# A change to a kernel

A Trainium2 kernel in Tile for eight cores. Each change is traced through the code before it is run; then its result is given, and at the end why.

## The inputs

From the reference program:

~~~python
kernel_name = 'mk_flamingo_gated_d1_seqx_r8_868bf6'
~~~

The reference program's inputs, by name, type and shape, before any split over the cores:

~~~text
x: bfloat16 [4, 256, 256]
ctx_512: bfloat16 [4, 256, 64]
g_xattn: bfloat16 [1]
g_ffn: bfloat16 [1]
L0_xattn_W_k: bfloat16 [64, 64]
L0_xattn_b_k: bfloat16 [64]
L0_xattn_ln_gamma: bfloat16 [256]
L0_xattn_ln_beta: bfloat16 [256]
L0_ffn_router_w: bfloat16 [256, 8]
L0_ffn_w1: bfloat16 [8, 256, 1024]
L0_ffn_w2: bfloat16 [8, 512, 256]
L0_ffn_w_gate: bfloat16 [256, 1024]
L0_ffn_w_up: bfloat16 [256, 1024]
L0_ffn_w_down: bfloat16 [1024, 256]
~~~

## The kernel

This version passes the check below.

~~~python
import concourse.bass as bass
import concourse.tile as tile
from concourse import mybir
from concourse.libnrt import PhysicalAddress, get_dma_mask_from_physical, logical_to_physical_core_id
BF = mybir.dt.bfloat16
F32 = mybir.dt.float32
I32 = mybir.dt.int32
ACT = mybir.ActivationFunctionType
ALU = mybir.AluOpType
AX = mybir.AxisListType
ENG = mybir.EngineType
C = 96
def input_shard_spec():
    batch = ("core_a", "core_b")
    return {
        "x": (batch, None, None),
        "ctx_512": (batch, None, None),
        "L0_ffn_w1": ("hbm", None, None),
        "L0_ffn_w2": ("hbm", None, None),
        "L0_ffn_w_gate": (None, "hbm"),
        "L0_ffn_w_up": (None, "hbm"),
        "L0_ffn_w_down": ("hbm", None),
    }
def kernel(tc, ins, outs):
    nc = tc.nc
    out = outs[0]
    with (
        tc.sbuf_pool(name="cst", bufs=1) as cst,
        tc.sbuf_pool(name="wk", bufs=2) as wk,
        tc.psum_pool(name="ps", bufs=1) as ps,
        tc.manual_schedule(engines={ENG.Activation, ENG.DVE, ENG.PE, ENG.Pool}),
    ):
        V, S, PE, GP = nc.vector, nc.scalar, nc.tensor, nc.gpsimd
        def sbt(name, shape, dt=F32):
            return cst.tile(shape, dt, name=name)
        def pst(tag, shape, dt=F32, bufs=2):
            return ps.tile(shape, dt, tag=tag, name="p" + tag, bufs=bufs)
        ctx_sb = sbt("ctx_sb", [128, 2, 64], BF)
        x_sb = [sbt(f"x_sb{t}", [128, 256], BF) for t in range(2)]
        wk_sb = sbt("wk_sb", [64, 64], BF)
        gam = sbt("gam", [128, 256], BF)
        bet = sbt("bet", [128, 256], BF)
        rw = sbt("rw", [128, 2, 8], BF)
        gx = sbt("gx", [128, 1], BF)
        gf = sbt("gf", [128, 1], BF)
        wg = sbt("wg", [128, 2, 512], BF)
        wu = sbt("wu", [128, 2, 512], BF)
        wd = sbt("wd", [128, 4, 256], BF)
        w1 = [sbt(f"w1_{e}", [128, 2, 1024], BF) for e in range(4)]
        w2 = [sbt(f"w2_{e}", [128, 4, 256], BF) for e in range(4)]
        nc.sync.dma_start(out=ctx_sb[:], in_=ins["ctx_512"][0].rearrange("(t p) d -> p t d", p=128))
        GP.dma_start(out=wk_sb[:], in_=ins["L0_xattn_W_k"][:, :])
        for t in range(2):
            nc.sync.dma_start(out=x_sb[t][:], in_=ins["x"][0, t * 128:t * 128 + 128, :])
        nc.sync.dma_start(out=gam[:], in_=ins["L0_xattn_ln_gamma"][:].unsqueeze(0).to_broadcast([128, 256]))
        nc.sync.dma_start(out=gx[:], in_=ins["g_xattn"][:].unsqueeze(0).to_broadcast([128, 1]))
        nc.sync.dma_start(out=bet[:], in_=ins["L0_xattn_ln_beta"][:].unsqueeze(0).to_broadcast([128, 256]))
        nc.sync.dma_start(out=gf[:], in_=ins["g_ffn"][:].unsqueeze(0).to_broadcast([128, 1]))
        nc.sync.dma_start(out=wg[:], in_=ins["L0_ffn_w_gate"].rearrange("(k p) f -> p k f", p=128))
        nc.sync.dma_start(out=wu[:], in_=ins["L0_ffn_w_up"].rearrange("(k p) f -> p k f", p=128))
        for e in range(4):
            nc.sync.dma_start(out=w1[e][:], in_=ins["L0_ffn_w1"][e].rearrange("(k p) f -> p k f", p=128))
            nc.sync.dma_start(out=w2[e][:], in_=ins["L0_ffn_w2"][e].rearrange("(k p) f -> p k f", p=128))
            if e == 0:
                nc.sync.dma_start(out=wd[:], in_=ins["L0_ffn_w_down"].rearrange("(k p) f -> p k f", p=128))
        cm = sbt("cm", [128, 128], BF)
        idb = sbt("idb", [128, 128], BF)
        idh = sbt("idh", [128, 128], BF)
        tri = sbt("tri", [128, 128], BF)
        ones = sbt("ones", [128, 512], BF)
        one = ones[:, 0:128]
        iot = sbt("iot", [128, C], BF)
        e5 = sbt("e5", [128, 1])
        V.memset(e5[:], 1e-5)
        S.preload_act_table_set("natural_log_exp_and_others")
        V.memset(idb[:], 0.0)
        V.memset(cm[:], 1.0 / 256)
        GP.affine_select(out=idb[:], in_=idb[:], pattern=[[-1, 128]], base=0, channel_multiplier=1, compare_op=ALU.not_equal, fill=1.0)
        V.memset(ones[:], 1.0)
        V.tensor_scalar(idh[:], idb[:], 0.5, None, ALU.mult)
        par = GP.partition_id() % 2
        GP.dma_start(out=rw[:, :, 0:4], in_=ins["L0_ffn_router_w"][:, bass.ds(par * 4, 4)].rearrange("(k p) e -> p k e", p=128))
        GP.dma_start(out=rw[:, :, 4:8], in_=ins["L0_ffn_router_w"][:, bass.ds(4 - par * 4, 4)].rearrange("(k p) e -> p k e", p=128))
        GP.affine_select(out=tri[:], in_=one, pattern=[[1, 128]], base=0, channel_multiplier=-1, compare_op=ALU.is_gt, fill=0.0)
        GP.iota(iot[:], pattern=[[1, C]], base=0, channel_multiplier=0, allow_small_or_imprecise_dtypes=True)
        def pair(name, w, dt=F32):
            return sbt(name, [128, 2, w], dt)
        s6, mv, cx, nm1, xc = pair("s6", 6), pair("mv", 2), pair("cx", 1), pair("nm1", 1), pair("xc", 256)
        sq, v, lv, q = pair("sq", 256, BF), pair("v", 1), pair("lv", 1), pair("q", 1)
        L, nm, ex, sm = pair("L", 256), pair("nm", 1), pair("ex", 256, BF), pair("sm", 1)
        rs, rt, x1c, lx = pair("rs", 1), pair("rt", 1), pair("x1c", 256, BF), pair("lx", 8)
        hn = [sbt(f"hn{t}", [128, 256], BF) for t in range(2)]
        v2, r2 = pair("v2", 1), pair("r2", 1)
        drt, eT = pair("drt", 128, BF), [sbt(f"eT{t}", [128, 2, 128], BF) for t in range(2)]
        l, m8, mk, mb, pm = pair("l", 8), pair("m8", 8), pair("mk", 4, BF), pair("mb", 4), pair("pm", 4, BF)
        av, dl, th, mh, g2 = pair("av", 1), pair("dl", 4), pair("th", 4), pair("mh", 4), pair("g2", 4, BF)
        hT = sbt("hT", [128, 2, 256], BF)
        xT = sbt("xT", [128, 2, 256], BF)
        cT = sbt("cT", [64, 256], BF)
        cc_sb = sbt("cc_sb", [128, 2, 64], BF)
        G = sbt("G", [64, 64], BF)
        M1 = sbt("M1", [64, 256], BF)
        Mg = sbt("Mg", [64, 256], BF)
        uT = [sbt(f"uT{t}", [64, 128], BF) for t in range(2)]
        cs = sbt("cs", [128, 8])
        eg, eg1, er, tgx, tgf = (sbt(n, [128, 1]) for n in ("eg", "eg1", "er", "tgx", "tgf"))
        ci = sbt("ci", [1, 1], I32)
        cf = sbt("cf", [1, 1])
        part = [sbt(f"part{t}", [128, 256], BF) for t in range(2)]
        every = sbt("every", [128, 4, 512], BF)
        o_sb = sbt("o_sb", [128, 1, 512], BF)
        op = [ps.tile([128, 256], F32, name=f"op{t}") for t in range(2)]
        def warm(n, w=512):
            for _ in range(n):
                PE.matmul(dmy[:, 0:w], lhsT=one, rhs=ones[:, 0:w], start=True, stop=True, skip_group_check=True)
        pmn = pst("u", [128, 65])
        for k in range(2):
            PE.matmul(pmn[:, 0:64], lhsT=cm[:], rhs=ctx_sb[:, k, :], start=(k == 0), stop=(k == 1))
        for k in range(2):
            PE.matmul(pmn[0:64, 64:65], lhsT=ctx_sb[:, k, :], rhs=cm[:, 0:1], start=(k == 0), stop=(k == 1))
        pcT = pst("g", [64, 256], BF)
        for k in range(2):
            PE.transpose(pcT[:, k * 128:k * 128 + 128], ctx_sb[:, k, :], idb[:])
        V.tensor_tensor(cc_sb[:], ctx_sb[:], pmn[:, 0:64].unsqueeze(1).to_broadcast([128, 2, 64]), ALU.subtract)
        V.tensor_scalar(cT[:], pcT[:], pmn[0:64, 64:65], None, ALU.subtract)
        px = [pst("s", [128, 2, 128], BF) for t in range(2)]
        for t in range(2):
            for k in range(2):
                PE.transpose(px[t][:, k, :], x_sb[t][:, k * 128:k * 128 + 128], idb[:])
            S.copy(xT[:, :, t * 128:t * 128 + 128], px[t][:])
            if t == 0:
                pG = pst("g", [64, 64])
                PE.matmul(pG[:], lhsT=wk_sb[:], rhs=wk_sb[:], start=True, stop=True)
                V.tensor_copy(G[:], pG[:])
            V.bn_stats(s6[:, t, :], x_sb[t][:])
        pu = [pst("u", [64, 128]) for t in range(2)]
        pM = pst("g", [64, 256])
        def u_T(t):
            for k in range(2):
                PE.matmul(pu[t][:], lhsT=cc_sb[:, k, :], rhs=xT[:, k, t * 128:t * 128 + 128], start=(k == 0), stop=(k == 1))
            V.tensor_copy(uT[t][:], pu[t][:])
        PE.matmul(pM[:], lhsT=G[:], rhs=cT[:], start=True, stop=True)
        u_T(0)
        S.copy(M1[:], pM[:])
        for t in range(2):
            V.bn_aggr(mv[:, t, :], s6[:, t, :])
        V.tensor_scalar(cx[:], mv[:, :, 1:2], 1e-5, 256e-6, ALU.add, ALU.mult)
        V.tensor_tensor(Mg[:], pM[:], gam[0:64, :], ALU.mult)
        S.activation(eg[:], gx[:], ACT.Exp, scale=2.0)
        sM = [pst("s", [128, 256]) for t in range(2)]
        sG = pst("g", [128, 2, 256])
        PE.matmul(sM[0][:], lhsT=uT[0][:], rhs=M1[:], start=True, stop=True)
        u_T(1)
        PE.matmul(sG[:, 0, :], lhsT=uT[0][:], rhs=Mg[:], start=True, stop=True)
        PE.matmul(sM[1][:], lhsT=uT[1][:], rhs=M1[:], start=True, stop=True)
        PE.matmul(sG[:, 1, :], lhsT=uT[1][:], rhs=Mg[:], start=True, stop=True)
        dmy = pst("u", [128, 512])
        for t in range(2):
            S.activation(sq[:, t, :], sM[t][:], ACT.Square, scale=1.0 / 16, accum_out=v[:, t, :])
            S.activation(lv[:, t, :], v[:, t, :], ACT.Ln, bias=cx[:, t, :])
            S.activation(q[:, t, :], lv[:, t, :], ACT.Exp, scale=-0.5)
        V.tensor_scalar(eg1[:], eg[:], 1.0, None, ALU.add)
        V.reciprocal(er[:], eg1[:])
        V.tensor_scalar(tgx[:], er[:], -2.0, 1.0, ALU.mult, ALU.add)
        V.scalar_tensor_tensor(nm1[:], tgx[:].unsqueeze(1).to_broadcast([128, 2, 1]), -1.0 / 256, mv[:, :, 0:1], ALU.mult, ALU.subtract)
        for t in range(2):
            GP.tensor_scalar(xc[:, t, :], x_sb[t][:], nm1[:, t, :], 1.0, ALU.add, ALU.mult)
        for t in range(2):
            PE.matmul(op[t][:], lhsT=idh[:], rhs=x_sb[t][:], start=True, stop=False, skip_group_check=True)
        warm(1)
        plg = pst("s", [128, 64])
        for k in range(2):
            PE.matmul(plg[:, 0:8], lhsT=one, rhs=rw[:, k, :], start=(k == 0), stop=(k == 1))
        for t in range(2):
            for k in range(2):
                PE.matmul(plg[:, 8 + 8 * t:16 + 8 * t], lhsT=xT[:, k, t * 128:t * 128 + 128], rhs=rw[:, k, :], start=(k == 0), stop=(k == 1))
        warm(3)
        for t in range(2):
            V.scalar_tensor_tensor(L[:, t, :], sG[:, t, :], q[:, t, :], bet[:], ALU.mult, ALU.add)
            if t == 1:
                V.tensor_copy(cs[:], plg[:, 0:8])
            V.tensor_reduce(nm[:, t, :], L[:, t, :], axis=AX.X, op=ALU.max, negate=True)
            S.activation(ex[:, t, :], L[:, t, :], ACT.Exp, bias=nm[:, t, :], accum_out=sm[:, t, :])
        warm(1, 256)
        peT = [pst("g", [128, 2, 128], BF) for t in range(2)]
        for t in range(2):
            for k in range(2):
                PE.transpose(peT[t][:, k, :], ex[:, t, k * 128:k * 128 + 128], idb[:])
            warm(1)
            S.copy(eT[t][:], peT[t][:]) if t == 0 else None
        for t in range(2):
            V.reciprocal(rs[:, t, :], sm[:, t, :])
            V.scalar_tensor_tensor(lx[:, t, :], cs[:], nm1[:, t, :], plg[:, 8 + 8 * t:16 + 8 * t], ALU.mult, ALU.add)
            V.tensor_tensor(rt[:, t, :], tgx[:], rs[:, t, :], ALU.mult)
            V.scalar_tensor_tensor(x1c[:, t, :], ex[:, t, :], rt[:, t, :], xc[:, t, :], ALU.mult, ALU.add)
            S.activation(sq[:, t, :], x1c[:, t, :], ACT.Square, scale=1.0 / 16, accum_out=v2[:, t, :])
            S.activation(lv[:, t, :], v2[:, t, :], ACT.Ln, bias=e5[:])
            S.activation(r2[:, t, :], lv[:, t, :], ACT.Exp, scale=-0.5)
        V.tensor_copy(eT[1][:], peT[1][:])
        def ex_rw(t):
            for k in range(2):
                PE.matmul(plg[:, 24 + 8 * t:32 + 8 * t], lhsT=eT[t][:, k, :], rhs=rw[:, k, :], start=(k == 0), stop=(k == 1))
        ex_rw(0)
        ph = [pst("s", [128, 2, 128], BF) for t in range(1)] * 2
        ph = [ph[0], pst("g", [128, 2, 128], BF)]
        def h_n(t):
            GP.tensor_scalar(drt[:, t, :], idh[:], 0.0, rt[:, t, :], ALU.add, ALU.mult)
            V.tensor_scalar(hn[t][:], x1c[:, t, :], r2[:, t, :], None, ALU.mult)
        def h_T(t):
            for k in range(2):
                PE.transpose(ph[t][:, k, :], hn[t][:, k * 128:k * 128 + 128], idb[:])
            (S.copy if t == 0 else V.tensor_copy)(hT[:, :, t * 128:t * 128 + 128], ph[t][:])
        h_n(0)
        ex_rw(1)
        for t in range(2):
            V.scalar_tensor_tensor(l[:, t, :], plg[:, 24 + 8 * t:32 + 8 * t], rt[:, t, :], lx[:, t, :], ALU.mult, ALU.add)
        h_T(0)
        h_n(1)
        for t in range(2):
            V.max(m8[:, t, :], l[:, t, :])
            PE.matmul(op[t][:], lhsT=drt[:, t, :], rhs=ex[:, t, :], start=False, stop=False, skip_group_check=True)
        V.tensor_tensor(mk[:], l[:, :, 0:4], m8[:, :, 1:2].to_broadcast([128, 2, 4]), ALU.is_ge)
        V.tensor_scalar(mb[:], mk[:], -512.0, 512.0, ALU.mult, ALU.add)
        S.preload_act_table_set("silu_and_others")
        sel = [sbt(f"sel{t}", [128, 4, C], BF) for t in range(2)]
        selg = [sbt(f"selg{t}", [128, 4, C], BF) for t in range(2)]
        hs = sbt("hs", [128, 2, 4 * C], BF)
        st = [sbt(f"st{t}", [C, 4, 128], BF) for t in range(2)]
        bc = [128, 4, C]
        def select(eng, t, io):
            return eng.tensor_tensor(sel[t][:], io[:].unsqueeze(1).to_broadcast(bc), pm[:, t, :].unsqueeze(2).to_broadcast(bc), ALU.is_equal)
        def weigh(eng, t):
            return eng.tensor_tensor(selg[t][:], sel[t][:], g2[:, t, :].unsqueeze(2).to_broadcast(bc), ALU.mult)
        pgs, pus = [], []
        def shared_up(c, t, half):
            if t == 0 and half == 0:
                pgs.append(pst("g", [128, 2, 256]))
                pus.append(pst("u", [128, 2, 256]))
            pp, w = ((pgs, wg), (pus, wu))[half]
            for f in range(2):
                cc = (c * 2 + f) * 128
                for k in range(2):
                    PE.matmul(pp[c][:, f, t * 128:t * 128 + 128], lhsT=w[:, k, cc:cc + 128], rhs=hT[:, k, t * 128:t * 128 + 128], start=(k == 0), stop=(k == 1))
        def shared_act(c):
            sg = wk.tile([128, 2, 256], BF, name="sg")
            S.activation(sg[:], pgs[c][:], ACT.Silu)
            return sg
        def shared_mul(sg, pu):
            ac = wk.tile([128, 2, 256], BF, name="ac")
            V.scalar_tensor_tensor(ac[:], sg[:], tgf[:], pu[:], ALU.mult, ALU.mult)
            return ac
        def shared_down(c, ac, fs_=(0, 1)):
            for f in fs_:
                for t in range(2):
                    PE.matmul(op[t][:], lhsT=ac[:, f, t * 128:t * 128 + 128], rhs=wd[:, c * 2 + f, :], start=False, stop=False, skip_group_check=True)
        acs = []
        def expert_up(e, hs, pre=None):
            pg = pst("g", [128, 4, C])
            pu = pst("u", [128, 4, C])
            for (pp, o) in ((pg, 0), (pu, 512)):
                for f in range(4):
                    for k in range(2):
                        PE.matmul(pp[:, f, :], lhsT=w1[e][:, k, o + f * 128:o + f * 128 + 128], rhs=hs[:, k, e * C:e * C + C], start=(k == 0), stop=(k == 1))
            sg = wk.tile([128, 4, C], BF, name="esg")
            S.activation(sg[:], pg[:], ACT.Silu)
            if pre:
                acs.append(pre())
            ac = wk.tile([128, 4, C], BF, name="eac")
            V.tensor_tensor(ac[:], sg[:], pu[:], ALU.mult)
            return ac
        def expert_down(e, ac):
            p = pst("s", [C, 256])
            for f in range(4):
                PE.matmul(p[:], lhsT=ac[:, f, :], rhs=w2[e][:, f, :], start=(f == 0), stop=(f == 3))
            y = wk.tile([C, 256], BF, name="y")
            (S.copy if e % 2 == 1 else V.tensor_copy)(y[:], p[:])
            return y
        def scatter(e, y):
            for t in range(2):
                PE.matmul(op[t][:], lhsT=st[t][:, e, :], rhs=y[:], start=False, stop=(e == 3), skip_group_check=True)
        shared_up(0, 0, 0)
        pos = plg[:, 40:48].rearrange("p (t e) -> p t e", t=2)
        cnt = plg[:, 48:52]
        PE.matmul(pos[:, 0, :], lhsT=tri[:], rhs=mk[:, 0, :], start=True, stop=True)
        PE.matmul(pos[:, 1, :], lhsT=one, rhs=mk[:, 0, :], start=True, stop=False)
        PE.matmul(pos[:, 1, :], lhsT=tri[:], rhs=mk[:, 1, :], start=False, stop=True)
        PE.matmul(cnt, lhsT=one, rhs=mk[:, 0, :], start=True, stop=False)
        PE.matmul(cnt, lhsT=one, rhs=mk[:, 1, :], start=False, stop=True)
        V.tensor_tensor(pm[:], mb[:], pos, ALU.add)
        h_T(1)
        select(V, 0, iot)
        V.tensor_reduce(cf[:], cnt[0:1, :], axis=AX.X, op=ALU.max)
        shared_up(0, 0, 1)
        for half in range(2):
            shared_up(1, 0, half)
        select(V, 1, iot)
        for half in range(2):
            shared_up(0, 1, half)
        sg0 = shared_act(0)
        V.tensor_tensor(av[:], m8[:, :, 0:1], m8[:, :, 1:2], ALU.add)
        V.tensor_copy(ci[:], cf[:])
        V.scalar_tensor_tensor(dl[:], av[:].to_broadcast([128, 2, 4]), -0.5, l[:, :, 0:4], ALU.mult, ALU.add)
        S.activation(tgf[:], gf[:], ACT.Tanh)
        for t in range(2):
            S.activation(th[:, t, :], dl[:, t, :], ACT.Tanh, scale=r2[:, t, :])
        pgt = [pst("s", [128, 4 * C]) for k in range(2)]
        for k in range(2):
            for t in range(2):
                PE.matmul(pgt[k][:], lhsT=hn[t][:, k * 128:k * 128 + 128], rhs=sel[t][:].rearrange("p e c -> p (e c)"), start=(t == 0), stop=(t == 1))
        V.tensor_scalar(mh[:], mk[:], 0.5, tgf[:], ALU.mult, ALU.mult)
        V.scalar_tensor_tensor(g2[:], th[:], 1.0, mh[:], ALU.add, ALU.mult)
        for t in range(2):
            weigh(GP, t)
        with tc.collective(replica_groups=[list(range(8))], shared_outs=[every[:]], shared_ins=[p[:] for p in part], sems=4) as cc:
            for half in range(2):
                shared_up(1, 1, half)
            ac0 = shared_mul(sg0, pus[0])
            for k in range(2):
                S.copy(hs[:, k, :], pgt[k][:])
            sg1 = shared_act(1)
            a = [None] * 4
            y = [None] * 4
            a[0] = expert_up(0, hs, pre=lambda: shared_mul(sg1, pus[1]))
            ac1 = acs[0]
            shared_down(0, ac0)
            a[1] = expert_up(1, hs)
            y[0] = expert_down(0, a[0])
            pst_ = pst("s", [C, 8, 128], BF)
            for t in range(2):
                for e in range(4):
                    PE.transpose(pst_[:, 4 * t + e, :], selg[t][:, e, :], idb[:])
            S.copy(st[0][:], pst_[:, 0:4, :])
            V.tensor_copy(st[1][:], pst_[:, 4:8, :])
            a[2] = expert_up(2, hs)
            y[1] = expert_down(1, a[1])
            scatter(0, y[0])
            a[3] = expert_up(3, hs)
            y[2] = expert_down(2, a[2])
            scatter(1, y[1])
            shared_down(1, ac1, (0,))
            y[3] = expert_down(3, a[3])
            shared_down(1, ac1, (1,))
            scatter(2, y[2])
            scatter(3, y[3])
            most = nc.values_load(ci[:], engines=(ENG.PE, ENG.Activation, ENG.DVE), min_val=0, max_val=256)
            fb = tc.alloc_semaphore("overflow")
            fg, fu, fs = pst("g", [128, 512]), pst("u", [128, 512]), pst("s", [128, 512])
            fsb = fs[:].bitcast(BF)
            io, hr = sbt("io", [128, C], BF), sbt("hr", [128, 2, 4 * C], BF)
            fsg, fac, fy = sbt("fsg", [128, 4, C], BF), sbt("fac", [128, 4, C], BF), sbt("fy", [C, 256], BF)
            with tc.If(most > C, preferred_fallthrough_block=False):
                finished = {}
                with tc.tile_critical(name="overflow", done=finished):
                    n = 0
                    def step(eng, *fns):
                        nonlocal n
                        eng.wait_ge(fb, n)
                        for f in fns:
                            i = f()
                        i.then_inc(fb, 1)
                        n += 1
                    for r in range(1, -(-256 // C)):
                        step(V, lambda: V.tensor_scalar(io[:], iot[:], float(r * C), None, ALU.add))
                        step(V, *[lambda t=t: select(V, t, io) for t in range(2)])
                        step(V, *[lambda t=t: weigh(V, t) for t in range(2)])
                        for k in range(2):
                            step(PE, *[lambda t=t: PE.matmul(fs[:, 0:4 * C], lhsT=hn[t][:, k * 128:k * 128 + 128], rhs=sel[t][:].rearrange("p e c -> p (e c)"), start=(t == 0), stop=(t == 1)) for t in range(2)])
                            step(V, lambda: V.tensor_copy(hr[:, k, :], fs[:, 0:4 * C]))
                        for t in range(2):
                            step(PE, *[lambda e=e: PE.transpose(fsb[0:C, e * 128:e * 128 + 128], selg[t][:, e, :], idb[:]) for e in range(4)])
                            step(V, lambda: V.tensor_copy(st[t][:].rearrange("p e c -> p (e c)"), fsb[0:C, 0:512]))
                        for e in range(4):
                            step(PE, *[lambda pp=pp, o=o, f=f, k=k: PE.matmul(pp[:, f * C:f * C + C], lhsT=w1[e][:, k, o + f * 128:o + f * 128 + 128], rhs=hr[:, k, e * C:e * C + C], start=(k == 0), stop=(k == 1)) for (pp, o) in ((fg, 0), (fu, 512)) for f in range(4) for k in range(2)])
                            step(S, lambda: S.activation(fsg[:].rearrange("p f c -> p (f c)"), fg[:, 0:4 * C], ACT.Silu))
                            step(V, lambda: V.tensor_tensor(fac[:].rearrange("p f c -> p (f c)"), fsg[:].rearrange("p f c -> p (f c)"), fu[:, 0:4 * C], ALU.mult))
                            step(PE, *[lambda f=f: PE.matmul(fs[0:C, 0:256], lhsT=fac[:, f, :], rhs=w2[e][:, f, :], start=(f == 0), stop=(f == 3)) for f in range(4)])
                            step(V, lambda: V.tensor_copy(fy[:], fs[0:C, 0:256]))
                            step(PE, *[lambda t=t: PE.matmul(op[t][:], lhsT=st[t][:, e, :], rhs=fy[:], start=False, stop=False, skip_group_check=True) for t in range(2)])
                    finished[(fb, n)] = [io, hr, fsg, fac, fy, fg, fu, fs, *op, *sel, *selg, *st, iot, pm, g2, *hn, idb, *w1, *w2]
            S.copy(part[0][:], op[0][:])
            V.tensor_copy(part[1][:], op[1][:])
            for arm in tc.SwitchCoreId([ENG.Pool, ENG.DVE, ENG.SP], n=256):
                me = int(arm) % 128
                base = arm.logical - arm.logical % 8
                r = arm.logical % 8
                def core(q):
                    return logical_to_physical_core_id(base + q, arm.node_id_4)
                def pnc(q):
                    return PhysicalAddress.from_phys(core(q), node_id=arm.node_id_4).pnc
                def engines(q, to):
                    return bin(get_dma_mask_from_physical(core(q), core(to))).count("1")
                if r == 0:
                    cc.wait_entry_barrier(synchronizes=[every[:]])
                    cc.wait_inc(cc.sems[0], 2 * engines(1, 0), acquire=[every[:, 0, :]])
                    for t in range(2):
                        c0, c1 = t * 256, t * 256 + 256
                        V.tensor_tensor(o_sb[:, 0, c0:c1], part[t][:], every[:, 0, c0:c1], ALU.add)
                    nc.sync.dma_start(out=out[0].rearrange("(t p) d -> p t d", p=128), in_=o_sb[:, 0, :].rearrange("p (t d) -> p t d", t=2))
                    for t in range(2):
                        c0, c1 = t * 256, t * 256 + 256
                        cc.wait_inc(cc.sems[2 + t], sum(engines(q, 0) for q in (2, 4, 6)), acquire=[every[:, 1:4, c0:c1]])
                        nc.sync.dma_start(out=out[1:4, t * 128:t * 128 + 128, :].rearrange("b p d -> p b d"), in_=every[:, 1:4, c0:c1])
                elif r == 1:
                    for t in range(2):
                        cc.remote_dma(every[:, 0, t * 256:t * 256 + 256], part[t][:], remote_sem=cc.sems[0], pid=pnc(0), routing_id=arm.pa.rid,
                                      dma_engine_mask=get_dma_mask_from_physical(me, core(0)))
                elif r % 2:
                    for t in range(2):
                        cc.remote_sem_update(cc.sems[t], pid=pnc(r - 1), routing_id=arm.pa.rid, release_for_reading=[part[t][:]],
                                             dma_engine_mask=get_dma_mask_from_physical(me, core(r - 1)))
                    for t in range(2):
                        cc.wait_inc(cc.sems[2 + t], engines(r - 1, 0), acquire_for_writing=[part[t][:]], block_collective=True)
                else:
                    for t in range(2):
                        cc.wait_inc(cc.sems[t], engines(r + 1, r), acquire=[part[t][:]], block_collective=True)
                        cc.remote_dma_fused([bass.RemoteDMATransfer(
                            srcs=[bass.Src(part[t][:]), bass.Src(part[t][:], pnc=pnc(r + 1), read_sem=cc.sems[2 + t].sem)],
                            dsts=[bass.Dst(every[:, r // 2, t * 256:t * 256 + 256], rid=arm.pa.rid, pnc=pnc(0), write_sem=cc.sems[2 + t].sem)],
                            dma_engine_mask=get_dma_mask_from_physical(me, core(0)), alu_op=bass.HOSTGEN_ALU_ADD)])
~~~

## The check

Each version is built for the chip and then run in the instruction-level simulator with its race detector on. The run must end, and the outputs must be finite and agree with the reference within bounds. A version can fail by a data race, a semaphore race, a deadlock, NaN or inf, wrong values, a read of memory that it has not written, or a refusal by the build. The simulator fills memory that was never written with NaN and refuses most reads of bytes that still belong to an earlier tile. Tile gives a tile its slot at its first write; tiles of one tag take their slots in the order in which the code first writes them, while other ready work may be reordered; a deadlock over slots is found when the kernel is built.

## Change 1, to the kernel above

~~~diff
--- before.py
+++ after.py
@@ -142,29 +142,29 @@
         PE.matmul(pM[:], lhsT=G[:], rhs=cT[:], start=True, stop=True)
         u_T(0)
         S.copy(M1[:], pM[:])
+        S.activation(eg[:], gx[:], ACT.Exp, scale=2.0)
+        sM = [pst("s", [128, 256]) for t in range(2)]
+        sG = [pst("g", [128, 256]) for t in range(2)]
+        u_T(1)
         for t in range(2):
             V.bn_aggr(mv[:, t, :], s6[:, t, :])
         V.tensor_scalar(cx[:], mv[:, :, 1:2], 1e-5, 256e-6, ALU.add, ALU.mult)
         V.tensor_tensor(Mg[:], pM[:], gam[0:64, :], ALU.mult)
-        S.activation(eg[:], gx[:], ACT.Exp, scale=2.0)
-        sM = [pst("s", [128, 256]) for t in range(2)]
-        sG = pst("g", [128, 2, 256])
-        PE.matmul(sM[0][:], lhsT=uT[0][:], rhs=M1[:], start=True, stop=True)
-        u_T(1)
-        PE.matmul(sG[:, 0, :], lhsT=uT[0][:], rhs=Mg[:], start=True, stop=True)
-        PE.matmul(sM[1][:], lhsT=uT[1][:], rhs=M1[:], start=True, stop=True)
-        PE.matmul(sG[:, 1, :], lhsT=uT[1][:], rhs=Mg[:], start=True, stop=True)
+        for t in range(2):
+            PE.matmul(sM[t][:], lhsT=uT[t][:], rhs=M1[:], start=True, stop=True)
+        for t in range(2):
+            PE.matmul(sG[t][:], lhsT=uT[t][:], rhs=Mg[:], start=True, stop=True)
         dmy = pst("u", [128, 512])
-        for t in range(2):
-            S.activation(sq[:, t, :], sM[t][:], ACT.Square, scale=1.0 / 16, accum_out=v[:, t, :])
-            S.activation(lv[:, t, :], v[:, t, :], ACT.Ln, bias=cx[:, t, :])
-            S.activation(q[:, t, :], lv[:, t, :], ACT.Exp, scale=-0.5)
         V.tensor_scalar(eg1[:], eg[:], 1.0, None, ALU.add)
         V.reciprocal(er[:], eg1[:])
         V.tensor_scalar(tgx[:], er[:], -2.0, 1.0, ALU.mult, ALU.add)
         V.scalar_tensor_tensor(nm1[:], tgx[:].unsqueeze(1).to_broadcast([128, 2, 1]), -1.0 / 256, mv[:, :, 0:1], ALU.mult, ALU.subtract)
         for t in range(2):
             GP.tensor_scalar(xc[:, t, :], x_sb[t][:], nm1[:, t, :], 1.0, ALU.add, ALU.mult)
+        for t in range(2):
+            S.activation(sq[:, t, :], sM[t][:], ACT.Square, scale=1.0 / 16, accum_out=v[:, t, :])
+            S.activation(lv[:, t, :], v[:, t, :], ACT.Ln, bias=cx[:, t, :])
+            S.activation(q[:, t, :], lv[:, t, :], ACT.Exp, scale=-0.5)
         for t in range(2):
             PE.matmul(op[t][:], lhsT=idh[:], rhs=x_sb[t][:], start=True, stop=False, skip_group_check=True)
         warm(1)
@@ -174,9 +174,9 @@
         for t in range(2):
             for k in range(2):
                 PE.matmul(plg[:, 8 + 8 * t:16 + 8 * t], lhsT=xT[:, k, t * 128:t * 128 + 128], rhs=rw[:, k, :], start=(k == 0), stop=(k == 1))
-        warm(3)
-        for t in range(2):
-            V.scalar_tensor_tensor(L[:, t, :], sG[:, t, :], q[:, t, :], bet[:], ALU.mult, ALU.add)
+        warm(2)
+        for t in range(2):
+            V.scalar_tensor_tensor(L[:, t, :], sG[t][:], q[:, t, :], bet[:], ALU.mult, ALU.add)
             if t == 1:
                 V.tensor_copy(cs[:], plg[:, 0:8])
             V.tensor_reduce(nm[:, t, :], L[:, t, :], axis=AX.X, op=ALU.max, negate=True)
@@ -201,15 +201,14 @@
             for k in range(2):
                 PE.matmul(plg[:, 24 + 8 * t:32 + 8 * t], lhsT=eT[t][:, k, :], rhs=rw[:, k, :], start=(k == 0), stop=(k == 1))
         ex_rw(0)
-        ph = [pst("s", [128, 2, 128], BF) for t in range(1)] * 2
-        ph = [ph[0], pst("g", [128, 2, 128], BF)]
+        ph = pst("s", [128, 2, 2, 128], BF)
         def h_n(t):
             GP.tensor_scalar(drt[:, t, :], idh[:], 0.0, rt[:, t, :], ALU.add, ALU.mult)
             V.tensor_scalar(hn[t][:], x1c[:, t, :], r2[:, t, :], None, ALU.mult)
         def h_T(t):
             for k in range(2):
-                PE.transpose(ph[t][:, k, :], hn[t][:, k * 128:k * 128 + 128], idb[:])
-            (S.copy if t == 0 else V.tensor_copy)(hT[:, :, t * 128:t * 128 + 128], ph[t][:])
+                PE.transpose(ph[:, t, k, :], hn[t][:, k * 128:k * 128 + 128], idb[:])
+            V.tensor_copy(hT[:, :, t * 128:t * 128 + 128], ph[:, t, :, :])
         h_n(0)
         ex_rw(1)
         for t in range(2):
@@ -218,8 +217,9 @@
         h_n(1)
         for t in range(2):
             V.max(m8[:, t, :], l[:, t, :])
-            PE.matmul(op[t][:], lhsT=drt[:, t, :], rhs=ex[:, t, :], start=False, stop=False, skip_group_check=True)
+        V.tensor_tensor(av[:], m8[:, :, 0:1], m8[:, :, 1:2], ALU.add)
         V.tensor_tensor(mk[:], l[:, :, 0:4], m8[:, :, 1:2].to_broadcast([128, 2, 4]), ALU.is_ge)
+        V.scalar_tensor_tensor(dl[:], av[:].to_broadcast([128, 2, 4]), -0.5, l[:, :, 0:4], ALU.mult, ALU.add)
         V.tensor_scalar(mb[:], mk[:], -512.0, 512.0, ALU.mult, ALU.add)
         S.preload_act_table_set("silu_and_others")
         sel = [sbt(f"sel{t}", [128, 4, C], BF) for t in range(2)]
@@ -288,25 +288,23 @@
         PE.matmul(cnt, lhsT=one, rhs=mk[:, 1, :], start=False, stop=True)
         V.tensor_tensor(pm[:], mb[:], pos, ALU.add)
         h_T(1)
+        V.tensor_reduce(cf[:], cnt[0:1, :], axis=AX.X, op=ALU.max)
         select(V, 0, iot)
-        V.tensor_reduce(cf[:], cnt[0:1, :], axis=AX.X, op=ALU.max)
+        select(GP, 1, iot)
         shared_up(0, 0, 1)
         for half in range(2):
             shared_up(1, 0, half)
-        select(V, 1, iot)
+        S.activation(tgf[:], gf[:], ACT.Tanh)
+        for t in range(2):
+            S.activation(th[:, t, :], dl[:, t, :], ACT.Tanh, scale=r2[:, t, :])
         for half in range(2):
             shared_up(0, 1, half)
         sg0 = shared_act(0)
-        V.tensor_tensor(av[:], m8[:, :, 0:1], m8[:, :, 1:2], ALU.add)
-        V.tensor_copy(ci[:], cf[:])
-        V.scalar_tensor_tensor(dl[:], av[:].to_broadcast([128, 2, 4]), -0.5, l[:, :, 0:4], ALU.mult, ALU.add)
-        S.activation(tgf[:], gf[:], ACT.Tanh)
-        for t in range(2):
-            S.activation(th[:, t, :], dl[:, t, :], ACT.Tanh, scale=r2[:, t, :])
         pgt = [pst("s", [128, 4 * C]) for k in range(2)]
         for k in range(2):
             for t in range(2):
                 PE.matmul(pgt[k][:], lhsT=hn[t][:, k * 128:k * 128 + 128], rhs=sel[t][:].rearrange("p e c -> p (e c)"), start=(t == 0), stop=(t == 1))
+        V.tensor_copy(ci[:], cf[:])
         V.tensor_scalar(mh[:], mk[:], 0.5, tgf[:], ALU.mult, ALU.mult)
         V.scalar_tensor_tensor(g2[:], th[:], 1.0, mh[:], ALU.add, ALU.mult)
         for t in range(2):
@@ -314,6 +312,8 @@
         with tc.collective(replica_groups=[list(range(8))], shared_outs=[every[:]], shared_ins=[p[:] for p in part], sems=4) as cc:
             for half in range(2):
                 shared_up(1, 1, half)
+            for t in range(2):
+                PE.matmul(op[t][:], lhsT=drt[:, t, :], rhs=ex[:, t, :], start=False, stop=False, skip_group_check=True)
             ac0 = shared_mul(sg0, pus[0])
             for k in range(2):
                 S.copy(hs[:, k, :], pgt[k][:])
~~~

### Trace

1. Hunks in order.
 - Score block: `u_T(1)` and the `eg` activation move earlier. `sG` becomes two "g" tiles [128, 256] F32. The four score matmuls run sM0, sM1, sG0, sG1. The Square/Ln/Exp loop is written after the `tgx`/`nm1`/`xc` code.
 - L block: `warm(3)` becomes `warm(2)`, and `L` reads `sG[t][:]`.
 - `ph`: one "s" tile [128, 2, 2, 128] BF replaces an "s" tile and a "g" tile. Both `hT` copies are on V.
 - The `drt` matmuls into `op` leave the `m8` loop. `av` and `dl` come earlier.
 - `cf` goes before the selects, `select(GP, 1, iot)` replaces V, the Tanh calls come before `sg0`, and `ci` comes later.
 - The `drt` matmuls return inside the collective, before `shared_down`.

2. PSUM space. Tags u, s and g hold two banks each, and `op0` and `op1` hold one each, so 8 banks in all. Every new tile fits one bank: `sG[t]` takes 1024 bytes, and `ph` takes 2*2*128*2 = 1024 bytes. No tag gains slots.

3. Does tag g still find slots in order? First writes run pcT, pG, pM, sG0, sG1, peT0, peT1, pgs0, pgs1.
 - pM needs pcT gone (`cT` read it). sG0 needs pG gone (`V.tensor_copy(G...)`, which the pM matmul already needs).
 - sG1 needs pM gone. Its readers are `S.copy(M1...)` and `V.tensor_tensor(Mg[:], pM[:], ...)`. The sG0 matmul, earlier on PE, already takes `Mg` as rhs and M1 feeds sM. V reaches Mg through the uT0 and uT1 copies and `bn_aggr`; the copies need PE work written before sM0.
 - peT0 needs sG0 read by L[0] and peT1 needs sG1 read by L[1]. The transposes of ex[0] need L[0] anyway, and ex[1] needs L[1].
 - pgs0 needs `S.copy(eT[0])` and pgs1 needs `V.tensor_copy(eT[1])`. Both are written before `shared_up(0, 0, 0)` and wait on nothing later. No cycle in g.

4. Tag s: px0, px1, sM0, sM1, plg, ph, pgt0, pgt1.
 - plg needs one of the sM banks, freed by a Square on S. The first Square needs only sM0; Ln 0 needs `cx`, which V writes before `Mg`. The second Square needs sM1. None of this needs plg.
 - ph needs the second sM bank, freed by Square 1, which L and ex have long required.
 - pgt0 and pgt1 need ph and plg freed. The last ph read is the second `V.tensor_copy(hT...)`. The last plg reads are `pm` and `cf`. All are on V ahead of `select(V, 0, iot)`, which both pgt tiles need as input. No later reader of plg or ph is printed.

5. Tag u: pmn, pu0, pu1, dmy, pus0, pus1. pu1 now comes sooner; it needs pmn released by `cc_sb` and `cT`, both before `u_T(0)` on V. dmy needs `uT[0]` copied. Its last write is the `warm(1)` of the peT loop, before `pus` is written.

6. Is `ph` in one bank a collision between V reading half 0 and PE writing half 1? The Trainium skill's PSUM page makes any two engines on one bank and quadrant collide, whatever the columns. PE order is transposes t=0, then `shared_up(0, 0, 0)`, pos and cnt, then transposes t=1. The pos matmuls take `mk`, which V writes after the t=0 `hT` copy. So PE enters half 1 only behind that copy, even without the bank dependency. The t=1 copy takes both t=1 transposes as input.

7. Do the t=1 transposes spoil half 0? By the same page a 2-byte transpose clears bits, not data, and writes pairs of aligned words. Runs are 128 unit-step elements, so each lands at its own address; half 0 has been consumed anyway. `ph[:, t, :, :]` is [128, 2, 128], which matches the `hT` slice.

8. V and PE around `h_T(0)`: V runs hn0, l0, l1, hT0 copy, hn1. l needs `ex_rw(1)`, which is before the transposes on PE. The copy needs transposes of hn0. No V instruction waits on a later V one. In the second stretch V does `pm` (pos on PE first), the hT1 copy (PE transposes after cnt), `cf`, select 0. PE's h_T(1) needs hn1, written earlier on V.

9. Moved `op` matmuls. `op[t]` gets `start=True` from idh, then `start=False` from drt, then shared_down and scatter. Only addition order changes: drt now comes right after `shared_up(1, 1, half)` and before the first `shared_down`. Each op tile owns its bank, so no other `first_mm` clears its bits. `drt` is written by GP in `h_n`, and `ex` is not rewritten after its activation. GP writes drt before select 1, so the operands of the `drt` matmuls do not wait for select 1; on PE these matmuls still stand behind the pgt matmuls, which take `sel[1]`. The overflow branch and the `part` copies come after.

10. `select(GP, 1, iot)`: operands `iot`, `pm`, `sel[1]` are SBUF BF, so GpSimd's lack of PSUM access does not matter. Same shapes and broadcasts as `weigh(GP, t)`. What is new is `ALU.is_equal` on that engine; the Trainium skill does not list Pool's comparison ops for tensor_tensor. It describes Pool elementwise work as a general software loop, computing in fp32, and names no exclusion. Values match exactly: a selected pm is an integer below 256, and an unselected one is at least 512. pm comes from V; iot is GP's own write on the same partitions, so no core reads another's partitions. `sel[1]` feeds PE's pgt and GP's weigh, both tracked accesses.

11. Tanh placement. `dl` reads `av`, from `m8` of both t, and `l`; all are written just before on V. `r2` was written before the silu preload. `tgf` now precedes `sg0` on S, and `mh`, `shared_mul` still read it later. No function set changes between the preload and these calls. `ci` copies `cf` on V, well before `values_load`.

12. Other operands: L has one PSUM input (`sG[t]`), and the new V forms of existing calls start at partition 0. `nm1` needs `tgx` and `mv`, both before it on V; `eg` is earlier on S. The overflow branch still uses sel, hn, pm and g2 under the same names, and semaphore counts in the collective do not change.

13. Weighing. Slots, bank order, accumulation and producers all close. The riskiest new access is the PE write of `ph[:, 1]` after V's read of `ph[:, 0]`; it is closed by `pos` taking `mk`, written by V after that copy. The remaining doubt is `is_equal` on GpSimd, which would be a build refusal. The forecast is that the version will pass.

Verdict before the run: it passes the check (chance of passing: 84 in 100).

### Result

The version was refused by the build.

~~~text
AssertionError: tensor_tensor on nc.gpsimd: is_equal with in0 dt.bfloat16, in1 dt.bfloat16 and out dt.bfloat16 has no Pool-engine datapath: with a floating-point out the Pool engine runs only pow, or add, subtract and mult on floating-point inputs (neuron-cc: NCC_IBIR766 "the Pool engine only supports pow/add/subtract/mult for float TensorTensor", or NCC_IXCG966 / NCC_IXCG083 when in0 is a 32- or 64-bit integer); use nc.vector.tensor_tensor
~~~

## Trying a fix

Steps 10 and 13 name the doubt that the message confirms. `select(GP, 1, iot)` issues `ALU.is_equal` with `iot`, `pm` and `sel[1]` all bfloat16, and Pool has no such datapath. As a `tensor_tensor`, the comparison must run on `V`. `weigh(GP, t)` uses `ALU.mult`, an allowed operation, so no other Pool line needs mending.

~~~diff
--- before.py
+++ after.py
@@ -291,5 +291,5 @@
         V.tensor_reduce(cf[:], cnt[0:1, :], axis=AX.X, op=ALU.max)
         select(V, 0, iot)
-        select(GP, 1, iot)
+        select(V, 1, iot)
         shared_up(0, 0, 1)
         for half in range(2):
~~~

The comparison returns to the engine that ran it before the change, at its new earlier place. It needs only `iot` and `pm`, both produced by then, and `pgt` still waits for `sel[1]`. No tile, bank or semaphore count is added. The refusal may have hidden a slot-order fault or a race in the reordered code, but steps 3 to 9 hold on a recount, so a pass is likely. Chance of passing: 90 in 100.

The patched version passed the check.

The run confirms that `ALU.is_equal` on GpSimd was the refused call and that no second fault hid behind it; the patched version was not run on a chip. The patch cures the fault for the check. It gives up the second select on GpSimd beside the first on `V`. The forecast's "steps 3 to 9 hold on a recount" is false for one sentence of step 9: the order of additions into `op` does not change.

## Why change 1 failed

The deciding rule comes from the build's message: with a floating-point output, a `tensor_tensor` on the Pool engine runs only pow, or add, subtract and mult on floating-point inputs. Before the change both selects ran on `V`, and the only `tensor_tensor` calls on `GP` were those of `weigh`, whose operation is on that list. The patch removes the unsupported instruction; the rest of change 1 stays and passes.

On a chip. The build refuses this version, so no program exists and nothing reaches a chip.

The trace in hindsight. Step 10 went wrong. It singled out the right line, saw that "What is new is `ALU.is_equal` on that engine", and then passed it because the page it read "names no exclusion". That closes a step on the absence of a rule. A general software loop is a way to run elementwise work; it is no evidence that the build accepts a given operation there.

The comparison with `weigh(GP, t)` covered shapes and broadcasts but not the operation. Its "Same shapes and broadcasts" is also false in part: `select` broadcasts both `iot` and `pm`, while `weigh` broadcasts only `g2` and reads `sel[t][:]` in full; the refusal does not turn on this. In the printed passing kernel no `GP.tensor_tensor` does a comparison: both selects use `V`, and so does the overflow branch. The comparisons on `GP` are `compare_op` arguments of `affine_select`, a different instruction. That pattern does not prove the rule, but it left the step open.

Step 13 ranked the `ph` bank order as the riskiest access and left `is_equal` as a remaining doubt. The one operation with no precedent on its engine deserved first place.

Step 9 also has a small slip that does not touch the verdict: it says "Only addition order changes". The `drt` matmuls still follow the `idh` matmuls and precede the first `shared_down`, and nothing else writes `op` in between. The order of additions into `op` is unchanged; only the place of those matmuls in the PE stream moves.

To carry over. When an elementwise `tensor_tensor` moves from the Vector engine to GpSimd, check its ALU operation together with its dtypes against what Pool accepts: with a floating-point output, the message allows only pow, or add, subtract and mult on floating-point inputs. A `mult` of the same shape already on that engine vouches for nothing about a comparison.
